# A change to a kernel

A Trainium2 kernel in raw Bass. Each change is traced through the code before it is run; then its result is given, and at the end why.

## The inputs

From the reference program:

~~~python
kernel_name = 'mk_vit_tower_cls_d1_tok_img768_r4_59e121'
~~~

The reference program's inputs, by name, type and shape:

~~~text
x: float32 [4, 3, 512, 192]
cls_tok: float32 [1, 1, 192]
L0_tok_freq_bands: float32 [6]
L0_tok_W: float32 [192, 6912]
L0_attn_norm1_w: float32 [192]
L0_attn_norm2_w: float32 [192]
L0_attn_wq: float32 [192, 512]
L0_attn_wk: float32 [192, 512]
L0_attn_wv: float32 [192, 192]
L0_attn_wo: float32 [192, 192]
L0_attn_bo: float32 [192]
L0_attn_u_param: float32 [8, 64]
L0_attn_v_param: float32 [8, 64]
L0_attn_w_pos: float32 [8, 64, 32]
L0_attn_w1: float32 [192, 384]
L0_attn_b1: float32 [384]
L0_attn_w2: float32 [384, 192]
L0_attn_b2: float32 [192]
L0_ffn_W1_w: float32 [192, 576]
L0_ffn_W1_b: float32 [576]
L0_ffn_W2_w: float32 [192, 192]
L0_ffn_W2_b: float32 [192]
L0_ffn_r_w: float32 [192, 8]
L0_ffn_r_b: float32 [8]
L0_ffn_fc_w: float32 [8, 192, 768]
L0_ffn_fc_b: float32 [8, 768]
L0_ffn_proj_w: float32 [8, 768, 192]
L0_ffn_proj_b: float32 [8, 192]
L0_ffn_ln1_w: float32 [192]
L0_ffn_ln1_b: float32 [192]
L0_ffn_ln2_w: float32 [192]
L0_ffn_ln2_b: float32 [192]
~~~

## The kernel

This version passes the check below. Parts that the changes do not touch are left out, as marked.

~~~python
from contextlib import ExitStack
import math
import numpy as np
import concourse.bass as bass
from concourse import mybir
ALU = mybir.AluOpType
ACT = mybir.ActivationFunctionType
AX = mybir.AxisListType
F32 = mybir.dt.float32
F32R = mybir.dt.float32r
BF16 = mybir.dt.bfloat16
U32 = mybir.dt.uint32
B = 4
# ... lines 14 to 32 left out
VW = 32
# ... lines 34 to 49 left out
def embed_phase(nc, s):
# ... lines 51 to 70 left out
    with ExitStack() as ctx:
# ... lines 72 to 153 left out
        def _(dve):
# ... lines 155 to 240 left out
            def image(b, first=False, more=True):
                for g in range(NE):
# ... lines 243 to 248 left out
                    elif more:
# ... lines 250 to 253 left out
                    elif more:
# ... lines 255 to 444 left out
def norm_phase(nc, s, tag, src, center=True, scaled=None, weighted=None, weight_cols=None, early=()):
# ... lines 446 to 454 left out
    with ExitStack() as ctx:
# ... lines 456 to 491 left out
        def _(pe):
# ... lines 493 to 506 left out
            def hand_back(gr):
                for n in range(G4 * NK * gr, G4 * NK * gr + G4 * NK):
                    w, k = order[n]
                    pe.wait_ge(inverted, gr * NK + k + 1)
                    if n >= SPREAD:
                        done = [order[m][1] for m in range(n - SPREAD + 1)]
                        before = done[-1]
                        pe.wait_ge(weighted_done if kinds[before] == "weighted" else scaled_done, done.count(before))
# ... lines 515 to 534 left out
                act.wait_ge(set_done, 1 + G4 + NK)
                act.wait_ge(var_done, gr + 1)
                for k, kind in enumerate(kinds):
                    act.activation(root[:, gr, k, :], var[gr], ACT.Sqrt, bias=bias[:, k:k + 1],
                                   scale=1.0 + EPS if kind == "weighted" and scaled is not None else 1.0).then_inc(root_done, 1)
        @block.vector
        def _(dve):
            def invert(gr):
                for k in range(NK):
                    dve.wait_ge(root_done, gr * NK + k + 1)
                    dve.reciprocal(root[:, gr, k, :], root[:, gr, k, :]).then_inc(inverted, 1)
            dve.memset(mean_w[:, :], 1.0 / D).then_inc(mean_set, 1)
            if center:
                for w in range(WINS):
                    dve.wait_ge(mean_done, w + 1)
                    dve.tensor_tensor(win(c_of, w), win(src, w), both(mean[w % 2]), ALU.subtract).then_inc(centered, 1)
            invert(0)
            if weighted is not None:
                dve.wait_ge(weight_in, 16)
            for n, (w, k) in enumerate(order):
                if n == G4 * NK // 2:
                    invert(1)
                dve.wait_ge(spread, n + 1)
                if kinds[k] == "weighted":
                    for c in range(2):
                        out = dve.scalar_tensor_tensor(out=win(weighted, w)[:, c, :], in0=win(c_of, w)[:, c, :],
                                                       scalar=weight[:, c:c + 1], in1=rows[n % SPREAD],
                                                       op0=ALU.mult, op1=ALU.mult)
                    out.then_inc(weighted_done, 1)
                else:
                    if center:
                        dve.wait_ge(squared, w + 1)
                    if weighted is not None:
                        dve.wait_ge(weighted_done, w + 1)
                    dve.tensor_tensor(win(scaled, w), win(c_of, w), both(rows[n % SPREAD]), ALU.mult).then_inc(scaled_done, 1)
def attention_phase(nc, s):
    ROWS, NTILE, PAIRS = s.SROWS, N // s.SROWS, H1 // 2
    NG, NU2 = H1 * NTILE, H1 * NTILE // 2
    AHEAD, LAG = 8, 4
    RT, MR, TT, RING = 4, 8, 8, s.RING
    RW = 32 + G4
    TERMS = (("hi", "hi"), ("lo", "hi"), ("hi", "lo"))
    row_of = lambda h: 32 * (h // G4) + h % G4
    head_of = lambda g: G4 * (g // (G4 * NTILE)) + g % G4
# ... lines 579 to 600 stand in the diff
    BANK = [bank for step in STEPS for bank, job in zip(BANKS, step) if job]
    jobs_at = lambda u: [JOBS.index(job) if job else None for job in STEPS[u]]
    NJ, NHI = len(JOBS), 20
    nth = lambda n: BANK[:n].count(BANK[n])
    per_image = {bank: BANK.count(bank) for bank in BANKS}
    OF_BEFORE = [n for n, (kind, a, i) in enumerate(JOBS) if kind == "project" or (kind, a, i) in (("keys", 1, 3), ("values", 1, 1))]
    OF_NEXT = [n for n, (kind, a, i) in enumerate(JOBS) if (kind in "qk" and a < 2) or kind == "p"]
    START = [("p", 0, 0), ("p", 0, 1), ("p", 1, 0), ("p", 1, 1), ("q", 0, 0), ("q", 0, 1), ("k", 0, 0), ("k", 0, 1),
             ("q", 1, 0), ("q", 1, 1), ("k", 1, 0), ("k", 1, 1)]
    NS = len(START)
    START_BANKS = (7, 0, 1, 2, 3, 6)
    def out_counts(b, *jobs):
        last = {}
        for before, n in sorted((job[3] if len(job) > 3 else 0, JOBS.index(job[:3])) for job in jobs):
            last[BANK[n]] = per_image[BANK[n]] * (b + before) + nth(n) + 1
        return [(job_out[bank], count) for bank, count in last.items()]
    hi_before = lambda n: sum(kind in "qkp" for kind, _, _ in JOBS[:n])
    ended = lambda b, *job: NS + NJ * b + JOBS.index(job) + 1
    sem = lambda n: s.sem(f"a_{n}")
    job_out = {bank: sem(f"job_out{bank}") for bank in BANKS}
    (table_set, pad_set, row_set, image_in, job_done, start_out, hi_done, rest1, part2, part3) = (
        sem("table_set"), sem("pad_set"), sem("row_set"), sem("image_in"), sem("job_done"), sem("start_out"), sem("hi_done"),
        sem("rest1"), sem("part2"), sem("part3"))
    stacked = [sem(f"stacked{i}") for i in range(2)]
    (pos_done, pos_out_a, pos_out_d, scores_done, biased, exp_done, total_inv, weighed, flipped, put_a, put_d) = (
        sem("pos_done"), sem("pos_out_a"), sem("pos_out_d"), sem("scores_done"), sem("biased"), sem("exp_done"),
        sem("total_inv"), sem("weighed"), sem("flipped"), sem("put_a"), sem("put_d"))
    (row_scored, row_biased, row_exp, row_inv, row_weighed, row_flipped, row_put, row_q_set, passed) = (
        sem("row_scored"), sem("row_biased"), sem("row_exp"), sem("row_inv"), sem("row_weighed"), sem("row_flipped"),
        sem("row_put"), sem("row_q_set"), sem("passed"))
    stored, bias_in = [sem(f"stored{i}") for i in range(RING)], [sem(f"bias_in{i}") for i in range(MR)]
    with ExitStack() as ctx:
        sb = lambda n, sh, dt=F32: ctx.enter_context(nc.sbuf_tensor(f"a_{n}", sh, dt))
        wq, wk, wv, wqpos, wo, bo = s.wq, s.wk, s.wv, s.wqpos, s.wo, s.bo
        table = sb("table", [3 * NPOS, PADL], BF16)
        h1 = sb("h1", [DC + 1, 2, PADL])
        v = sb("v", [ROWS, NTILE, H1 * VW])
        v_mask, v_last = sb("v_mask", [RW, H1 * VW]), sb("v_last", [RW, H1 * VW])
        q = {part: sb(f"q_{part}", [128, PAIRS, PADL], F32R) for part in ("hi", "lo")}
        k = {part: sb(f"k_{part}", [128, PAIRS, PADL + 2], F32R) for part in ("hi", "lo")}
        parts = sb("parts", [128, 2, 3, PADL], BF16)
        rest = sb("rest", [128, PADL])
        qpos = sb("qpos", [3 * NPOS, H1, PADL], BF16)
# ... lines 644 to 662 left out
        def _(sp):
            sp.dma_start(v_mask[:, :], s.d["a_vmask"]).then_inc(table_set, 16)
            def stack(i, hg):
                sp.wait_ge(part3, i * 2 + hg + 1)
                stand_alone(sp, passed)
                if not isinstance(i, int) or i:
                    sp.wait_ge(pos_done, i * NG - NG + hg * (NG // 2) + NG // 2)
                    stand_alone(sp, passed)
                    sp.wait_ge(row_q_set, i * 2 - 1)
# ... lines 672 to 693 left out
            def image(b, first, more):
                for u in range(NU2):
                    for g in (2 * u + AHEAD, 2 * u + AHEAD + 1):
                        if g < NG:
                            store(b, g, first)
                        elif more:
# ... lines 700 to 702 left out
                        elif more:
# ... lines 704 to 708 left out
            stack(0, 0)
            stack(0, 1)
            for g in range(AHEAD):
                store(0, g, True)
                if g >= LAG:
                    load(0, g - LAG, True)
            image(0, True, True)
            with sp.Fori(1, B - 1) as b:
                image(b, False, True)
            image(B - 1, False, False)
        @block.gpsimd
        def _(pool):
            pool.memset(bias[:, :, L:PADL], -BIG).then_inc(pad_set, 1)
            pool.memset(k["hi"][:, :, PADL:PADL + 2].bitcast(F32), 0.0).then_inc(pad_set, 1)
            pool.memset(k["lo"][:, :, PADL:PADL + 2].bitcast(F32), 0.0).then_inc(pad_set, 1)
            pool.memset(on[:, :, L:PADL], 0.0).then_inc(pad_set, 1)
            pool.memset(lastT[:, :], 0.0).then_inc(pad_set, 1)
            pool.wait_ge(pad_set, 9)
            pool.memset(row_qpos[:, :, :], 0.0).then_inc(row_set, 1)
            pool.wait_ge(row_set, 1)
            pool.memset(row_bias[:, :], 0.0).then_inc(row_set, 1)
            pool.memset(row_q[:, :, :, :].bitcast(F32), 0.0).then_inc(row_set, 1)
            pool.wait_ge(row_set, 3)
            pool.memset(row_bias[:, L:PADL], -BIG).then_inc(row_set, 1)
            pool.wait_ge(pad_set, 9)
            pool.wait_ge(row_set, 4)
            def third_part(i, hg):
                pool.wait_ge(rest1, i * 4 + hg * 2 + 2)
                pool.wait_ge(part2, i * 2 + hg + 1)
                stand_alone(pool, passed)
                pool.tensor_tensor(parts[:, hg, 2, :], rest[:, :], parts[:, hg, 1, :], ALU.subtract).then_inc(part3, 1)
            def load_image(i, first):
                if not first:
                    pool.wait_ge(job_done, ended(i - 1, "v_last", 0, 0))
                pool.tensor_copy(h1[:, :, :], s.h1T[:, :, bass.ds(i, 1), :].rearrange("p c b n -> p c (b n)")).then_inc(image_in, 1)
            def last_positions(b, first):
                pool.wait_ge(stacked[0], 16 * 3 * G4 * (b + 1))
                pool.wait_ge(stacked[1], 16 * 3 * G4 * (b + 1))
                if not first:
                    pool.wait_ge(job_done, ended(b - 1, "row_position", 0, 0))
                stand_alone(pool, passed)
                for h in range(H1):
                    out = pool.tensor_copy(row_qpos[:, h, row_of(h):row_of(h) + 1], qpos[:, h, L - 1:L])
# ... lines 752 to 758 stand in the diff
                stand_alone(pool, passed)
                for p in range(PAIRS):
                    for i, part in enumerate(("hi", "lo")):
                        out = pool.tensor_scalar(row_q[:, p, i, row_of(2 * p):row_of(2 * p) + 2], head_mask[:, :],
                                                 q[part][:, p, L - 1:L].bitcast(F32), 1.0, ALU.mult, ALU.mult)
                out.then_inc(row_q_set, 1)
            def image(b, first, more):
                for u in range(NU2):
                    for g in (2 * u, 2 * u + 1):
                        pool.wait_ge(total_inv, b * NG + g + 1)
# ... lines 769 to 775 stand in the diff
                        pool.wait_ge(image_in, b + 1)
# ... lines 777 to 785 stand in the diff
                        pool.wait_ge(row_weighed, b + 1)
                    if more and u == 9:
                        third_part(b + 1, 0)
                    if more and u == 14:
                        third_part(b + 1, 1)
            third_part(0, 0)
            third_part(0, 1)
            image(0, True, True)
            with pool.Fori(1, B - 1) as b:
                image(b, False, True)
            image(B - 1, False, False)
        @block.tensor
        def _(pe):
            def product(i, kind, a, w, bank):
                wt = {"p": wqpos, "q": wq, "k": wk}[kind]
                for c in range(2):
                    rows = DC + c
                    x = s.h1T[0:rows, c, bass.ds(i, 1), window(w)].rearrange("p b n -> p (b n)")
                    mm = pe.matmul(s.bank[bank][:, 0:HALF], wt[0:rows, c, 128 * a:128 * a + 128], x, start=c == 0, stop=c == 1)
                return mm
            def value_rows(b, t0, t1, bank):
                pe.wait_ge(image_in, b + 1)
                for t in range(t0, t1):
                    for c in range(2):
                        mm = pe.matmul(s.bank[bank][:, (t - t0) * H1 * VW:(t - t0 + 1) * H1 * VW],
                                       h1[0:DC + c, c, ROWS * t:ROWS * t + ROWS], wv[0:DC + c, c, :], start=c == 0, stop=c == 1)
                return mm
            def last_value_row(bank):
                for c in range(2):
                    mm = pe.matmul(s.bank[bank][0:RW, 0:H1 * VW], h1[0:DC + c, c, L - 1:L].broadcast_to([DC + c, RW]),
                                   wv[0:DC + c, c, :], start=c == 0, stop=c == 1)
                return mm
            def last_keys(b, hg, t, bank):
                g = hg * (NG // 2) + G4 * t
                pe.wait_ge(weighed, b * NG + g + G4)
                stand_alone(pe, passed)
                return pe.matmul(s.bank[bank][32 * hg:32 * hg + G4, 0:ROWS],
                                 scores[:, g % TT:g % TT + G4, L - 1:L].rearrange("p g n -> p (g n)"), s.ident[:, :],
                                 start=True, stop=True)
            def values(b, hg, w, bank):
                pe.wait_ge(put_a, b * (NG // 2) + hg * (NG // 4) + (w + 1) * (NG // 8))
                pe.wait_ge(put_d, b * (NG // 2) + hg * (NG // 4) + (w + 1) * (NG // 8))
                for jb in range(NTILE):
                    for n in range(G4):
                        h = hg * G4 + n
                        pe.matmul(s.bank[bank][VW * n:VW * n + VW, 0:2 * ROWS], v[:, jb, VW * h:VW * h + VW],
                                  probsT[:, n, jb, 2 * ROWS * w:2 * ROWS * (w + 1)], start=jb == 0, stop=False, skip_group_check=True)
                return pe.matmul(s.bank[bank][:, 0:2 * ROWS], v_last[:, 128 * hg:128 * hg + 128],
                                 lastT[:, 2 * ROWS * w:2 * ROWS * (w + 1)], start=False, stop=True,
                                 skip_group_check=True)
            def row_position(bank):
                for h in range(H1):
                    mm = pe.matmul(s.bank[bank][0:RW, 0:HALF], row_qpos[:, h, :], table[:, 0:HALF], start=h == 0, stop=h == H1 - 1)
                return mm
            def row_values(b, bank):
                pe.wait_ge(row_put, b + 1)
                for hg in range(2):
# ... lines 843 to 847 left out
                    mm = pe.matmul(s.bank[bank][:, hg:hg + 1], v_last[:, 128 * hg:128 * hg + 128],
                                   row_scores[:, L - 1:L], start=False, stop=True, skip_group_check=True)
                return mm
            def project(c, w, bank):
# ... lines 852 to 855 left out
            def wait_out(b, *jobs, own=None):
                for out, count in out_counts(b, *jobs):
                    if own is None or out is not job_out[own]:
                        pe.wait_ge(out, count)
            def run(b, of, n):
# ... lines 861 to 864 left out
                elif kind == "keys":
                    mm = last_keys(of, a, i, bank)
                elif kind == "values":
                    made = [("keys", a, 2 * i, -(n in OF_BEFORE)), ("keys", a, 2 * i + 1, 0)]
                    if (a, i) == (0, 0):
                        made += [("v", 0, 2), ("v", 2, 4), ("v_last", 0, 0)]
                    wait_out(b, *made, own=bank)
                    mm = values(of, a, i, bank)
                elif kind == "project":
                    wait_out(b, ("values", 1, 1, 0), ("values", 0, 1, -1), ("row_values", 0, 0, -1), own=bank)
                    mm = project(a, i, bank)
                elif kind == "v":
                    mm = value_rows(of, a, i, bank)
                elif kind == "v_last":
                    mm = last_value_row(bank)
                elif kind == "row_position":
                    pe.wait_ge(row_q_set, b * 2 + 1)
                    mm = row_position(bank)
                else:
                    mm = row_values(b, bank)
                mm.then_inc(job_done, 1)
            def job(b, n, first, more):
                if n is None:
                    return
                bank = BANK[n]
                pe.wait_ge(job_out[bank], per_image[bank] * b + nth(n))
                if (first and n in OF_BEFORE) or (not more and n in OF_NEXT):
                    pe.wait_ge(job_done, NS + NJ * b + n)
                    pe.sem_inc(job_out[bank], 1)
                    pe.sem_inc(job_done, 1)
                    return
                if bank != 7:
                    pe.wait_ge(biased, b * NG + 2 * AT[n] + (1 if bank == 0 else 2))
                run(b, b + (n in OF_NEXT) - (n in OF_BEFORE), n)
            def position(b, g, first):
                i0, h = ROWS * tile_of(g), head_of(g)
                if g >= 1 or not first:
                    if g % 2:
                        pe.wait_ge(pos_out_a, b * (NG // 2) + g // 2 + 1)
                    else:
                        pe.wait_ge(pos_out_d, b * (NG // 2) + g // 2)
                if g % (NG // 2) == 0:
                    pe.wait_ge(stacked[g // (NG // 2)], 16 * 3 * G4 * (b + 1))
                for w in range(2):
                    mm = pe.matmul(s.bank[4 + w][:, 0:HALF], qpos[:, h, i0:i0 + ROWS], table[:, window(w)], start=True, stop=True)
                mm.then_inc(pos_done, 1)
            def score(b, u, first):
                p, i0 = pair_of(u), ROWS * tile_of(2 * u)
                if u or not first:
# ... lines 914 to 920 stand in the diff
                for w in range(2):
                    for n, (q_part, k_part) in enumerate(TERMS):
                        for e in range(2):
                            rows = slice(DK1 * e, DK1 * e + DK1)
                            mm = pe.matmul(s.bank[2 * e + w][:, 0:HALF + 1], q[q_part][rows, p, i0:i0 + ROWS],
                                           k[k_part][rows, p, w * HALF:w * HALF + HALF + 1], start=n == 0, stop=n == 2)
                            if w == 1 and n == 2:
                                mm.then_inc(scores_done, 1)
            def score_row(b):
                pe.wait_ge(biased, b * NG + 2 * 8 + 1)
                pe.wait_ge(row_q_set, b * 2 + 2)
                wait_out(b, ("k", 3, 0), ("k", 3, 1))
                stand_alone(pe, passed)
                for w in range(2):
                    for p in range(PAIRS):
                        for n, (q_part, k_part) in enumerate(TERMS):
                            mm = pe.matmul(s.bank[w][0:RW, 0:HALF + 1], row_q[:, p, ("hi", "lo").index(q_part), :],
                                           k[k_part][:, p, w * HALF:w * HALF + HALF + 1], start=p == n == 0, stop=p == PAIRS - 1 and n == 2)
                mm.then_inc(row_scored, 1)
            def flip(b, g, first):
                pe.wait_ge(weighed, b * NG + g + 1)
                if g % 2:
# ... lines 943 to 949 stand in the diff
                                      s.ident[:, :])
# ... lines 951 to 957 stand in the diff
                                      s.ident[0:RW, 0:RW])
                mm.then_inc(row_flipped, 1)
            def step(b, u, first, more):
                in_own, in_even, in_odd = jobs_at(u)
                def ahead(g):
                    if g < NG:
                        position(b, g, False)
                    elif more:
                        position(b + 1, g - NG, False)
                def behind(g):
                    if g >= 0:
                        flip(b, g, first)
# ... lines 970 to 976 stand in the diff
                ahead(2 * u + AHEAD)
                job(b, in_even, first, more)
                job(b, in_odd, first, more)
                ahead(2 * u + AHEAD + 1)
                behind(2 * u - 1)
                if u == 8:
                    score_row(b)
            def image(b, first, more):
                for u in range(NU2):
                    step(b, u, first, more)
            def finish(b):
                flip(b - 1, NG - 2, False)
                flip(b - 1, NG - 1, False)
                for n in OF_BEFORE:
                    pe.wait_ge(job_out[BANK[n]], per_image[BANK[n]] * b + nth(n))
                    if BANK[n] != 7:
                        pe.wait_ge(biased, b * NG)
                    run(b, b - 1, n)
            for n, (kind, a, w) in enumerate(START):
                if n >= len(START_BANKS):
                    pe.wait_ge(start_out, n - len(START_BANKS) + 1)
                product(0, kind, a, w, START_BANKS[n % len(START_BANKS)]).then_inc(job_done, 1)
            pe.wait_ge(table_set, 17)
            for g in range(AHEAD):
                position(0, g, True)
            pe.wait_ge(start_out, NS)
            image(0, True, True)
            with pe.Fori(1, B - 1) as b:
                image(b, False, True)
            image(B - 1, False, False)
            finish(B)
        @block.scalar
        def _(act):
            def take(b, i, count, hi_count, kind, a, w, bank, first):
                act.wait_ge(job_done, count)
                if kind == "p":
                    if not first:
                        act.wait_ge(stacked[a], 16 * 3 * G4 * i)
                    act.copy(parts[:, a, 0, window(w)], s.bank[bank][:, 0:HALF]).then_inc(hi_done, 1)
                    if w:
                        act.wait_ge(rest1, i * 4 + a * 2 + 2)
                        act.copy(parts[:, a, 1, :], rest[:, :]).then_inc(part2, 1)
                else:
# ... lines 1020 to 1025 left out
            def job(b, n, first, more):
                if n is None or (first and n in OF_BEFORE) or (not more and n in OF_NEXT):
                    return
                kind, a, i = JOBS[n]
                bank, out, count = s.bank[BANK[n]], job_out[BANK[n]], NS + NJ * b + n + 1
                if kind in "qkp":
                    take(b, b + (n in OF_NEXT), count, NS + NHI * b + hi_before(n), kind, a, i, BANK[n], first and n not in OF_NEXT)
                elif kind == "values":
                    act.wait_ge(job_done, count)
                    act.copy(on[:, a, 2 * ROWS * i:2 * ROWS * (i + 1)], bank[:, 0:2 * ROWS]).then_inc(out, 1)
                elif kind == "v" and a == 0:
                    act.wait_ge(job_done, count)
                    act.copy(v[:, a:i, :], bank[:, 0:(i - a) * H1 * VW].rearrange("p (t n) -> p t n", t=i - a)).then_inc(out, 1)
                elif kind == "row_position":
                    act.wait_ge(job_done, count)
                    act.copy(row_bias[:, REACH:REACH + HALF], bank[0:RW, 0:HALF]).then_inc(out, 1)
                elif kind == "row_values":
                    act.wait_ge(job_done, count)
                    act.copy(on[:, :, L - 1:L], bank[:, 0:2].unsqueeze(2)).then_inc(out, 1)
            def position_out(b, g, first):
                act.wait_ge(pos_done, b * NG + g + 1)
                if g >= RT or not first:
                    act.wait_ge(stored[(g - RT) % RING], 16 * (b * (NG // RING) + (g - RT) // RING + 1))
                act.copy(halves(pos[:, g % RT, :]), psum2(2)).then_inc(pos_out_a, 1)
            def weigh(b, g):
                act.wait_ge(biased, b * NG + g + 1)
                act.activation(scores[:, g % TT, :], scores[:, g % TT, :], ACT.Exp, bias=least[:, g % TT:g % TT + 1], scale=-1.0,
                               accum_out=total[:, g % TT:g % TT + 1]).then_inc(exp_done, 1)
            def weigh_row(b):
                act.wait_ge(row_biased, b + 1)
                act.activation(row_scores[:, :], row_scores[:, :], ACT.Exp, bias=row_least[:, :], scale=-1.0,
                               accum_out=row_total[:, :]).then_inc(row_exp, 1)
            def put(b, g, first):
                act.wait_ge(flipped, b * NG + g + 1)
                if g == NG // 2 or g == NG // 2 + 2 * G4:
                    act.wait_ge(job_done, ended(b, "values", 0, (g - NG // 2) // (2 * G4)))
                elif not first and g == 0:
                    act.wait_ge(job_done, ended(b - 1, "values", 1, 0))
                elif not first and g == 2 * G4:
                    act.wait_ge(job_done, ended(b, "values", 1, 1))
                i0 = ROWS * tile_of(g)
                act.copy(probsT[:, g % G4, :, i0:i0 + ROWS], s.bank[FLIP].rearrange("p (j n) -> p j n", j=NTILE)).then_inc(put_a, 1)
            def put_row(b):
                act.wait_ge(row_flipped, b + 1)
# ... lines 1070 to 1076 stand in the diff
                if 2 * u + AHEAD < NG:
                    position_out(b, 2 * u + AHEAD, first)
                elif more:
                    position_out(b + 1, 2 * u + AHEAD - NG, False)
                if u:
# ... lines 1082 to 1090 stand in the diff
                for u in range(NU2):
                    step(b, u, first, more)
            act.wait_ge(pad_set, 9)
            act.wait_ge(row_set, 4)
            for n, (kind, a, w) in enumerate(START):
                take(0, 0, n + 1, n, kind, a, w, START_BANKS[n % len(START_BANKS)], True)
            for g in range(0, AHEAD, 2):
                position_out(0, g, True)
            image(0, True, True)
            with act.Fori(1, B - 1) as b:
                image(b, False, True)
            image(B - 1, False, False)
            put(B - 1, NG - 2, False)
            act.wait_ge(job_done, NS + NJ * B + 2)
            act.copy(on[:, 1, 2 * ROWS:N], s.bank[7][:, 0:2 * ROWS]).then_inc(job_out[7], 1)
        @block.vector
        def _(dve):
            dve.tensor_copy(table[:, :], s.raw_table).then_inc(table_set, 1)
            dve.memset(head_mask[0:DK1, 0:1], 1.0).then_inc(pad_set, 1)
            dve.memset(head_mask[0:DK1, 1:2], 0.0).then_inc(pad_set, 1)
            dve.memset(head_mask[DK1:128, 0:1], 0.0).then_inc(pad_set, 1)
            dve.memset(head_mask[DK1:128, 1:2], 1.0).then_inc(pad_set, 1)
            dve.wait_ge(pad_set, 9)
            dve.wait_ge(row_set, 4)
            def take(i, hi_count, kind, a, w, bank, out, first):
                dve.wait_ge(hi_done, hi_count + 1)
                if kind == "p":
                    if a:
                        dve.wait_ge(part3, i * 2 + 1)
                    elif not first:
                        dve.wait_ge(part3, i * 2)
                    dve.tensor_tensor(rest[:, window(w)], s.bank[bank][:, 0:HALF], parts[:, a, 0, window(w)], ALU.subtract).then_inc(rest1, 1)
                    dve.wait_ge(rest1, i * 4 + a * 2 + w + 1)
                    dve.sem_inc(out, 1)
                else:
                    t = q if kind == "q" else k
                    dve.tensor_tensor(t["lo"][:, a, window(w)], s.bank[bank][:, 0:HALF], t["hi"][:, a, window(w)].bitcast(F32),
                                      ALU.subtract).then_inc(out, 1)
            def project_out(b, c, w, count, bank):
                dve.wait_ge(job_done, count)
                y = s.yT[:, c, bass.ds(b, 1), window(w)].rearrange("p b n -> p (b n)")
                dve.scalar_tensor_tensor(out=y, in0=s.bank[bank][0:DC, 0:HALF], scalar=bo[:, c:c + 1], in1=y,
                                         op0=ALU.add, op1=ALU.add).then_inc(job_out[bank], 1)
            def keys_out(hg, t, count, bank):
                dve.wait_ge(job_done, count)
                rows = slice(32 * hg, 32 * hg + G4)
                dve.tensor_copy(lastT[rows, ROWS * t:ROWS * t + ROWS], s.bank[bank][rows, 0:ROWS]).then_inc(job_out[bank], 1)
            def job(b, n, first, more):
# ... lines 1139 to 1142 left out
                count = NS + NJ * b + n + 1
                if kind in "qkp":
                    take(b + (n in OF_NEXT), NS + NHI * b + hi_before(n), kind, a, i, bank, out, False)
                elif kind == "keys":
                    keys_out(a, i, count, bank)
                elif kind == "project":
                    project_out(b - 1, a, i, count, bank)
                elif kind == "v" and a:
                    dve.wait_ge(job_done, count)
                    dve.tensor_copy(v[:, a:i, :], s.bank[bank][:, 0:(i - a) * H1 * VW].rearrange("p (t n) -> p t n", t=i - a)).then_inc(out, 1)
                elif kind == "v_last":
                    dve.wait_ge(job_done, count)
                    dve.tensor_tensor(v_last[:, :], s.bank[bank][0:RW, 0:H1 * VW], v_mask[:, :], ALU.mult).then_inc(out, 1)
            def position_out(b, g, first):
                dve.wait_ge(pos_done, b * NG + g + 1)
                if g >= RT or not first:
                    dve.wait_ge(stored[(g - RT) % RING], 16 * (b * (NG // RING) + (g - RT) // RING + 1))
                dve.tensor_copy(halves(pos[:, g % RT, :]), psum2(2)).then_inc(pos_out_d, 1)
            def add_bias(b, g, first):
                dve.wait_ge(scores_done, b * NG + g + 1)
                dve.wait_ge(bias_in[g % MR], 16 * (b * (NG // MR) + g // MR + 1))
                if g >= TT or not first:
                    dve.wait_ge(flipped, b * NG + g - TT + 1)
                stand_alone(dve, passed)
                dve.tensor_tensor_reduce(halves(scores[:, g % TT, :]), psum2(g % 2), halves(bias[:, g % MR, :]), -1.0 / 8, BIG, ALU.add,
                                         ALU.min, least[:, g % TT:g % TT + 1]).then_inc(biased, 1)
            def add_bias_row(b, first):
                dve.wait_ge(row_scored, b + 1)
                for out, count in out_counts(b, ("row_position", 0, 0)):
                    dve.wait_ge(out, count)
                if not first:
                    dve.wait_ge(job_done, ended(b - 1, "row_values", 0, 0))
                stand_alone(dve, passed)
                dve.tensor_tensor_reduce(halves(row_scores[:, :]), psum2(0, RW), halves(row_bias[:, :]), -1.0 / 8, BIG, ALU.add,
                                         ALU.min, row_least[:, :]).then_inc(row_biased, 1)
            def put(b, g, first):
                dve.wait_ge(flipped, b * NG + g + 1)
                i0 = ROWS * tile_of(g)
                dve.tensor_copy(probsT[:, g % G4, :, i0:i0 + ROWS], s.bank[FLIP].rearrange("p (j n) -> p j n", j=NTILE)).then_inc(put_d, 1)
            def invert(b, g):
                dve.wait_ge(exp_done, b * NG + g + 1)
                dve.reciprocal(inv[:, g % TT:g % TT + 1], total[:, g % TT:g % TT + 1]).then_inc(total_inv, 1)
            def step(b, u, first, more):
# ... lines 1186 to 1196 stand in the diff
                invert(b, 2 * u)
                job(b, in_even, first, more)
                job(b, in_odd, first, more)
                if 2 * u + AHEAD + 1 < NG:
                    position_out(b, 2 * u + AHEAD + 1, first)
                elif more:
                    position_out(b + 1, 2 * u + AHEAD + 1 - NG, False)
                if u:
# ... lines 1205 to 1210 stand in the diff
                for u in range(NU2):
                    step(b, u, first, more)
            for n, (kind, a, w) in enumerate(START):
                take(0, n, kind, a, w, START_BANKS[n % len(START_BANKS)], start_out, True)
            for g in range(1, AHEAD, 2):
                position_out(0, g, True)
            image(0, True, True)
# ... lines 1218 to 1229 stand in the diff
        sem("w_hi"), sem("w_lo"), sem("x_hi"), sem("x_lo"))
    up_done, gelu_done, hidden_hi, hidden_lo, down_done, added, summed = (
        sem("up_done"), sem("gelu_done"), sem("hidden_hi"), sem("hidden_lo"), sem("down_done"), sem("added"), sem("summed"))
    MC = FF1 // 128
    EVEN = HALF - HALF % 2
    TERMS = ((0, 0), (0, 1), (1, 0))
    span = lambda w: slice(0, EVEN) if w % 2 == 0 else slice(EVEN, PADL)
    width = lambda w: EVEN if w % 2 == 0 else PADL - EVEN
    with ExitStack() as ctx:
        sb = lambda n, sh, dt=F32: ctx.enter_context(nc.sbuf_tensor(f"m_{n}", sh, dt))
        w1, w2, b2 = s.m_w1[0:DC + 1], s.m_w2[:], s.m_b2
        w1_parts, w2_parts = sb("w1_parts", [DC + 1, 2, 2, FF1], F32R), sb("w2_parts", [128, 2, MC, D], F32R)
        x = sb("x", [DC + 1, 2, 2, B, PADL], F32R)
        whole = sb("whole", [128, 2, MC, PADL - EVEN])
        hidden = sb("hidden", [128, 2, 2, MC, PADL - EVEN], F32R)
        block = ctx.enter_context(nc.Block(no_gpsimd_drain=True))
        @block.tensor
        def _(pe):
            def up(w):
                if w == 0:
                    pe.wait_ge(w_lo, 1)
                pe.wait_ge(x_lo, w // 2 + 1)
                if w >= 2:
                    pe.wait_ge(gelu_done, (w - 1) * MC)
                for m in range(MC):
                    for n, (pw, px) in enumerate(TERMS):
                        for c in range(2):
                            mm = pe.matmul(s.bank[3 * (w % 2) + m][:, 0:width(w)],
                                           w1_parts[0:DC + c, pw, c, 128 * m:128 * m + 128],
                                           x[0:DC + c, px, c, w // 2, span(w)], start=n == c == 0, stop=n == 2 and c == 1)
                    mm.then_inc(up_done, 1)
            def down(w):
                if w == 0:
                    pe.wait_ge(w_lo, 2)
                pe.wait_ge(hidden_lo, w + 1)
                if w >= 1:
                    pe.wait_ge(added, 2 * w)
                for c in range(2):
                    for m in range(MC):
                        for n, (pw, ph) in enumerate(TERMS):
                            mm = pe.matmul(s.bank[6 + c][0:DC, 0:width(w)], w2_parts[:, pw, m, DC * c:DC * c + DC],
                                           hidden[:, w % 2, ph, m, 0:width(w)], start=m == n == 0,
                                           stop=m == MC - 1 and n == 2)
# ... lines 1273 to 1328 left out
def channel_attention_phase(nc, s):
    sem = lambda n: s.sem(f"c_{n}")
    (set_done, image_in, qk_done, qk_out, gram_done, masked, exp_done, inverted, weighed, turned, turned_out,
     v_done, v_out, o_done, o_out, stored, flipped, flipped_out, out_done, added) = (
        sem("set_done"), sem("image_in"), sem("qk_done"), sem("qk_out"), sem("gram_done"),
# ... lines 1334 to 1338 left out
    with ExitStack() as ctx:
# ... lines 1340 to 1366 left out
        def _(pe):
            pe.sem_inc(o_out, 2)
            with pe.Fori(0, B) as b:
                pe.wait_ge(image_in, b + 1)
# ... lines 1371 to 1441 left out
        def _(dve):
            dve.memset(z[DC:DC + 1, :, :], 1.0).then_inc(set_done, 1)
            dve.memset(o[:, :, :, L:PADL], 0.0).then_inc(set_done, 1)
            with dve.Fori(0, B) as b:
                dve.wait_ge(set_done, 2)
                dve.tensor_copy(z[0:DC, :, :], s.yT[:, :, bass.ds(b, 1), :].rearrange("p c b n -> p c (b n)")).then_inc(image_in, 1)
# ... lines 1448 to 1546 left out
def experts_phase(nc, s):
# ... lines 1548 to 1561 left out
    with ExitStack() as ctx:
# ... lines 1563 to 1658 left out
        def _(act):
# ... lines 1660 to 1671 left out
            def image(b, more):
                for k in range(TOPK):
# ... lines 1674 to 1683 left out
                    elif more:
# ... lines 1685 to 1692 left out
        def _(dve):
# ... lines 1694 to 1727 left out
            def image(b, more):
                for k in range(TOPK):
# ... lines 1730 to 1735 left out
                    elif more:
# ... lines 1737 to 1938 left out
~~~

## The check

Each version is built for the chip and then run in the instruction-level simulator with its race detector on. The run must end, and the outputs must be finite and agree with the reference within bounds. A version can fail by a data race, a semaphore race, a deadlock, NaN or inf, wrong values, a read of memory that it has not written, or a refusal by the build. The simulator fills memory that was never written with NaN and refuses most reads of bytes that still belong to an earlier tile.

## Change 1, to the kernel above

~~~diff
--- before.py
+++ after.py
@@ -579,22 +579,23 @@
     tile_of = lambda g: g % (G4 * NTILE) // G4
     pair_of = lambda u: 2 * (u // (2 * NTILE)) + u % 2
     STEPS = [
-        (("keys", 1, 3), ("q", 2, 0), None),
-        (("values", 1, 1), ("q", 2, 1), None),
-        (("project", 0, 0), ("k", 2, 0), ("project", 0, 1)),
-        (("project", 1, 0), ("keys", 0, 0), ("project", 1, 1)),
-        (("v", 0, 2), ("v", 2, 4), ("v_last", 0, 0)),
-        (("keys", 0, 1), ("values", 0, 0), ("k", 2, 1)),
-        (("q", 3, 0), ("q", 3, 1), ("keys", 0, 2)),
-        (("k", 3, 0), ("k", 3, 1), ("row_position", 0, 0)),
-        (("p", 0, 0), None, ("p", 0, 1)),
-        (("keys", 0, 3), ("values", 0, 1), ("q", 0, 0)),
-        (("q", 0, 1), ("k", 0, 0), ("keys", 1, 0)),
-        (("k", 0, 1), ("row_values", 0, 0), ("q", 1, 0)),
-        (("q", 1, 1), None, ("keys", 1, 1)),
-        (("values", 1, 0), ("p", 1, 0), None),
-        (("p", 1, 1), ("k", 1, 0), ("keys", 1, 2)),
-        (("k", 1, 1), None, None)]
+        (None, ("q", 2, 0), ("q", 2, 1)),
+        (("keys", 1, 3), ("k", 2, 0), ("k", 2, 1)),
+        (("values", 1, 1), ("v", 0, 2), ("v", 2, 4)),
+        (("project", 0, 0), ("keys", 0, 0), ("v_last", 0, 0)),
+        (("project", 0, 1), ("q", 3, 0), None),
+        (("project", 1, 0), ("q", 3, 1), ("keys", 0, 1)),
+        (("project", 1, 1), ("values", 0, 0), ("k", 3, 0)),
+        (("k", 3, 1), ("row_position", 0, 0), ("keys", 0, 2)),
+        (("p", 0, 0), ("p", 0, 1), None),
+        (("q", 0, 0), None, ("keys", 0, 3)),
+        (("values", 0, 1), ("q", 0, 1), None),
+        (("k", 0, 0), ("k", 0, 1), ("keys", 1, 0)),
+        (("p", 1, 0), ("p", 1, 1), None),
+        (("q", 1, 0), ("q", 1, 1), ("keys", 1, 1)),
+        (("values", 1, 0), ("row_values", 0, 0), ("k", 1, 0)),
+        (("k", 1, 1), None, ("keys", 1, 2))]
+    ROW_TURN = 13
     BANKS = (7, 0, 2)
     JOBS = [job for step in STEPS for job in step if job]
     AT = [u for u, step in enumerate(STEPS) for job in step if job]
@@ -752,7 +753,7 @@
                 out.then_inc(row_q_set, 1)
             def last_queries(b, first):
                 pool.wait_ge(start_out, NS)
-                for out, count in out_counts(b, ("q", 3, 0), ("q", 3, 1), ("keys", 0, 2)):
+                for out, count in out_counts(b, ("q", 2, 1), ("q", 3, 1), ("project", 1, 0)):
                     pool.wait_ge(out, count)
                 if not first:
                     pool.wait_ge(row_scored, b)
@@ -769,7 +770,7 @@
                         stand_alone(pool, passed)
                         pool.tensor_scalar(scores[:, g % TT, :], scores[:, g % TT, :], inv[:, g % TT:g % TT + 1], 1.0, ALU.mult,
                                            ALU.mult).then_inc(weighed, 1)
-                    if u in (2, 5, 9):
+                    if u in (2, 5, 6, 9, 10):
                         pool.wait_ge(weighed, b * NG + 2 * u + 2)
                     if u == 2:
                         load_image(b, first)
@@ -777,9 +778,10 @@
                     if u == 5:
                         last_positions(b, first)
                         pool.wait_ge(row_q_set, b * 2 + 1)
-                    if u == 7:
+                    if u == 6:
                         last_queries(b, first)
-                    if u == 9:
+                        pool.wait_ge(row_q_set, b * 2 + 2)
+                    if u == 10:
                         pool.wait_ge(row_inv, b + 1)
                         stand_alone(pool, passed)
                         pool.tensor_scalar(row_scores[:, :], row_scores[:, :], row_recip[:, :], 1.0, ALU.mult, ALU.mult).then_inc(row_weighed, 1)
@@ -914,7 +916,7 @@
                     pe.wait_ge(biased, b * NG + 2 * u)
                 if u == 9:
                     pe.wait_ge(row_biased, b + 1)
-                made = [job for job in STEPS[u - 1][1:] if job] if u else []
+                made = [job if u else job + (-1,) for job in STEPS[u - 1][1:] if job and (u or not first)]
                 if u % (2 * NTILE) < 2 and (p >= 2 or not first):
                     made += [(kind, p, w, -(p < 2)) for kind in "qk" for w in range(2)]
                 wait_out(b, *made)
@@ -943,7 +945,7 @@
                     pe.wait_ge(put_a, b * (NG // 2) + g // 2 + 1)
                 elif g or not first:
                     pe.wait_ge(put_d, b * (NG // 2) + g // 2)
-                if g == 18:
+                if g == 2 * ROW_TURN - 2:
                     pe.wait_ge(row_put, b + 1)
                 for jb in range(NTILE):
                     mm = pe.transpose(s.bank[FLIP][:, ROWS * jb:ROWS * jb + ROWS], scores[:, g % TT, ROWS * jb:ROWS * jb + ROWS],
@@ -951,7 +953,7 @@
                 mm.then_inc(flipped, 1)
             def flip_row(b):
                 pe.wait_ge(row_weighed, b + 1)
-                pe.wait_ge(put_d, b * (NG // 2) + 9)
+                pe.wait_ge(put_d, b * (NG // 2) + ROW_TURN - 1)
                 stand_alone(pe, passed)
                 for jb in range(NTILE):
                     mm = pe.transpose(s.bank[FLIP][:, RW * jb:RW * jb + RW], row_scores[:, ROWS * jb:ROWS * jb + ROWS],
@@ -970,7 +972,7 @@
                     elif not first:
                         flip(b - 1, g + NG, False)
                 score(b, u, first)
-                if u == 10:
+                if u == ROW_TURN:
                     flip_row(b)
                 job(b, in_own, first, more)
                 behind(2 * u - 2)
@@ -1070,7 +1072,7 @@
                 act.copy(rowT[:, :, :], s.bank[FLIP][:, 0:NTILE * RW].rearrange("p (j n) -> p j n", j=NTILE)).then_inc(row_put, 1)
             def step(b, u, first, more):
                 in_own, in_even, in_odd = jobs_at(u)
-                if u == 10:
+                if u == ROW_TURN:
                     put_row(b)
                 weigh(b, 2 * u)
                 job(b, in_own, first, more)
@@ -1082,9 +1084,9 @@
                     put(b, 2 * u - 2, first)
                 elif not first:
                     put(b - 1, NG - 2, False)
+                weigh(b, 2 * u + 1)
                 job(b, in_even, first, more)
                 job(b, in_odd, first, more)
-                weigh(b, 2 * u + 1)
                 if u == 8:
                     weigh_row(b)
             def image(b, first, more):
@@ -1186,11 +1188,7 @@
                 in_own, in_even, in_odd = jobs_at(u)
                 add_bias(b, 2 * u, first)
                 add_bias(b, 2 * u + 1, first)
-                if u:
-                    invert(b, 2 * u - 1)
-                elif not first:
-                    invert(b - 1, NG - 1)
-                if u == 9:
+                if u == 10:
                     dve.wait_ge(row_exp, b + 1)
                     dve.reciprocal(row_recip[:, :], row_total[:, :]).then_inc(row_inv, 1)
                 job(b, in_own, first, more)
@@ -1205,6 +1203,7 @@
                     put(b, 2 * u - 1, first)
                 elif not first:
                     put(b - 1, NG - 1, False)
+                invert(b, 2 * u + 1)
                 if u == 8:
                     add_bias_row(b, first)
             def image(b, first, more):
@@ -1218,12 +1217,11 @@
             with dve.Fori(1, B - 1) as b:
                 image(b, False, True)
             image(B - 1, False, False)
-            invert(B - 1, NG - 1)
             put(B - 1, NG - 1, False)
             end = NS + NJ * B
             keys_out(1, NTILE - 1, end + 1, 7)
             for n in range(4):
-                project_out(B - 1, n // 2, n % 2, end + 3 + n, (7, 2)[n % 2])
+                project_out(B - 1, n // 2, n % 2, end + 3 + n, 7)
 def mlp_phase(nc, s):
     sem = lambda n: s.sem(f"m_{n}")
     w_hi, w_lo, x_hi, x_lo = (
~~~

### Trace

1. The diff, hunk by hunk.
   - `STEPS` is reordered over banks 7, 0, 2, and `ROW_TURN = 13` is added. `JOBS`, `BANK`, `AT` and every count derived from them move.
   - Pool: `last_queries` gets new `out_counts`, moves from u 7 to 6 and gains a `row_q_set` wait. The row scaling moves from u 9 to 10.
   - PE: `score` also waits for step 15's jobs of the previous image. The row flip moves from step 10 to 13.
   - ACT: `put_row` moves to 13, and `weigh(2u+1)` goes before the even and odd jobs.
   - DVE: `invert(2u+1)` moves to the end of its own step, and the row reciprocal to step 10. The tail uses bank 7 for all four projections.

2. Sizes. There are 16 rows of `STEPS`, so `NU2` is 16 and `NG` is 32; `H1` is 8, `NTILE` is 4 and `PAIRS` is 4. The old rows hold 2+2+3+3+3+3+3+3+2+3+3+3+2+2+3+1 = 41 jobs. The new rows hold 2+3+3+3+2+3+3+3+2+2+2+3+2+3+3+2 = 41. The q, k and p jobs number 8+8+4 = 20, which agrees with `NHI`.

3. Does the tail still match? `OF_BEFORE` is now indices 2, 5, 8, 11, 13, 16: keys(1,3), values(1,1) and four projections, all bank 7, nth 0 to 5. `finish` issues them in that order, so `end + 1`, `end + 2` and `end + 3 + n` match the DVE and ACT waits. `project_out(..., 7)` reads the bank actually written. This part is consistent.

4. Step 15 now puts keys(1,2) in bank 2. Does score(0) of the next image overwrite it? `made = [job if u else job + (-1,) ...]` yields `("keys",1,2,-1)`, and `out_counts` gives `per_image[2] * (b - 1) + nth + 1`. That covers bank 2. For the first image the list is empty, as no image ran before. Closed.

5. Does the new inverse order stall? In step u, DVE does `add_bias` for 2u and 2u+1 first. ACT does `weigh(2u+1)` after `put(2u-2)`, whose flip needs weighed 2u-1. DVE's final `invert(2u+1)` then finds `exp_done` at 2u+2. At step 0 no earlier inverse is missing, since each step finishes its own. No cycle appears here.

6. The row chain: Pool at u=6 waits for q(2,1) of step 0 and for q(3,1) and project(1,0) of step 5, all issued earlier. `row_q_set` reaches 2b+2 before step 8's `score_row`. ACT's `weigh_row` ends step 8, the DVE reciprocal opens step 10, and Pool scales at u=10. At step 13 `put_d` must be 16b+12, which is `put(23)` at the end of DVE step 12; PE flips 23 in its step 12. `flip(24)` waits for `row_put`. Row_values runs in step 14 after that. The chain advances.

7. Are the moved keys and values safe in their slots? keys(0,3) reads scores g 12 to 15 at step 9. The overwriting `add_bias(20)` waits for `scores_done` 21 from step 10, after that matmul; the skill states that matmuls complete in program order. values(0,0) at step 6 follows project(1,1) in `JOBS`, and ACT's copy into `on` waits for its `job_done`, so old readers of `on` have finished. These close.

8. The remaining user of banks 0 and 1 is `score_row`, run at `if u == 8` after that step's jobs. It writes `s.bank[w][0:RW, 0:HALF + 1]`, w = 0 and 1. The old step 8 was `("p",0,0), None, ("p",0,1)`: bank 0 free, second p job in bank 2. The new row is `(("p", 0, 0), ("p", 0, 1), None)`, so p(0,1), index 23, is produced into bank 0 immediately before. Does something order its readers ahead of `score_row`?

9. The readers are ACT's `act.copy(parts[:, a, 0, window(w)], s.bank[bank][:, 0:HALF])` and then DVE's `dve.tensor_tensor(rest[:, window(w)], s.bank[bank][:, 0:HALF], ...)`, which waits for `hi_done`. Only after that subtraction does `dve.sem_inc(out, 1)` raise `job_out[0]`.
   - `score_row` waits for `biased >= 32b + 17`, met by `add_bias(16)` at the start of DVE step 8, before the p(0,1) subtraction.
   - `row_q_set >= 2b + 2` comes from Pool u=6.
   - `wait_out(b, ("k", 3, 0), ("k", 3, 1))` covers k(3,0), bank 2, step 6, and k(3,1), bank 7, step 7. Neither is bank 0, and both precede index 23.

10. Could an instruction between the job and `score_row` supply the order? `ahead(25)` calls `position(b, 25)`, which waits for `pos_out_a >= 16b + 13`: ACT's `position_out(24)`, before ACT's even job. `behind(15)` calls `flip(15)`, which waits for weighed 16 and `put_a >= 16b + 8`: ACT's `put(14)`, also before ACT's even job. The body of `stand_alone` is not printed; its argument is only `passed`, and no printed line ties that to `job_out[0]`. The wait for p(0,1) does exist in score(9), through `STEPS[8][1:]`, but score(9) comes after `score_row`.

11. For b=0, step 8, PE may therefore start the w=0 matmuls into bank 0, partitions 0 to RW-1, while ACT or DVE still reads partitions 0 to 127 of it. The Trainium skill (the PSUM page) says a TensorE write and a ScalarE or VectorE access to one bank and quadrant at once is a collision which the hardware does not arbitrate. If the write lands first, the low part of p is also wrong.

12. Weighing. Steps 3 to 7 found counts that agree and no stall before step 8. The missing order in bank 0 is structural and recurs in every image but the last: it depends on no drawn input. Wrong values could follow, but the unordered write and read come first. The forecast is a race in PSUM bank 0 between `score_row` and the evacuation of p(0,1).

Verdict before the run: it fails with a data race (chance of passing: 5 in 100).

### Result

The version deadlocked.

~~~text
DeadlockException: Deadlock detected!
simulate(): machine quiescent with 25 timeline(s) still parked — deadlock:
  Core 0: DVE waits for PE, PE waits for PL, PL waits for DVE.
  The program has branches, so an instruction said to be still to come may never run.
  Core 0: DVE is stuck at I-7800 (TensorCopy, kernel.py:1154): a_job_done (Sem186) is 18 and must be >= 20. PE I-4087 (Matmult, kernel.py:812) would add 1, but comes 3 instructions after I-4084, where PE is stuck; 122 more instructions would add to it.
  Core 0: PE is stuck at I-4084 (Matmult, kernel.py:812): a_image_in (Sem185) is 0 and must be >= 1. PL I-3402 (TensorCopy, kernel.py:744) would add 1, but comes 2 instructions after I-3399, where PL is st
~~~

## Trying a fix

DVE is parked on `v(2,4)` of image 0: NS 12 plus index 7 plus 1 gives the 20, against 18. PE is parked in `value_rows` for `v(0,2)`, on `a_image_in` 0 against 1. The message is cut at Pool, but `load_image` follows both scalings of u 2, and g 5 needs `total_inv` 6. `invert(b, 2 * u + 1)` gives it only after DVE's `v(2,4)` copy. Moving the v jobs from step 4 to step 2, with that late inverse, closes the ring. A repair can load earlier: u 1 needs only `total_inv` 4, given in DVE step 1, and keeps the new job order. The wait on `weighed` moves too. The bank 0 race of trace steps 9 and 10 remains behind it, so `score_row` must also wait for p(0,1).

~~~diff
--- before.py
+++ after.py
@@ -771,7 +771,7 @@
                         pool.tensor_scalar(scores[:, g % TT, :], scores[:, g % TT, :], inv[:, g % TT:g % TT + 1], 1.0, ALU.mult,
                                            ALU.mult).then_inc(weighed, 1)
-                    if u in (2, 5, 6, 9, 10):
+                    if u in (1, 5, 6, 9, 10):
                         pool.wait_ge(weighed, b * NG + 2 * u + 2)
-                    if u == 2:
+                    if u == 1:
                         load_image(b, first)
                         pool.wait_ge(image_in, b + 1)
@@ -932,5 +932,5 @@
                 pe.wait_ge(biased, b * NG + 2 * 8 + 1)
                 pe.wait_ge(row_q_set, b * 2 + 2)
-                wait_out(b, ("k", 3, 0), ("k", 3, 1))
+                wait_out(b, ("k", 3, 0), ("k", 3, 1), ("p", 0, 1))
                 stand_alone(pe, passed)
                 for w in range(2):
~~~

Pool now copies `h1` before DVE enters its step 2 jobs. The previous image's `v_last` job, the last reader of `h1`, is in step 3 and stays awaited. The p(0,1) wait needs only ACT and DVE jobs of step 8, which do not need `score_row`; in the last image PE raises that count itself. Counts for the other moved jobs agree. The risk is a left-out line of SP or `stand_alone`, so passing is likely. Chance of passing: 82 in 100.

The patched version passed the check.

The run confirms that the ring is gone and that no further fault stops the simulator; it was not run on a chip. The wait for p(0,1) is not proven, as no run tested it alone. The patch cures the fault and keeps the new job order. It gives up starting `score_row` during the evacuation of p(0,1). The forecast's "before DVE enters its step 2 jobs" is false: the copy may overlap DVE's wait for `v(2,4)`.

## Why change 1 failed

What decides is the rule in the code that each queue runs in order: a ring of queues, each waiting for a later instruction of the next, cannot advance. Before the change v stood in step 4. By then `invert(b, 2 * u - 1)` had opened step 3 on DVE, ahead of that step's jobs, so Pool could finish u=2 and load the image. That protected the v jobs; the inverse opening step 3 would not have protected them in step 2. A chip would hang too, since the Trainium skill's page on debugging hangs names unsatisfiable semaphore waits as a cause (not run).

The trace in hindsight. Step 5 went wrong. It closed with "No cycle appears here" after following `invert` only against `weigh` and `put`. It assumed that the DVE jobs between `invert(b, 2 * u)` and the moved `invert(b, 2 * u + 1)` needed nothing from Pool. It did not visit `load_image` at u=2 or `pe.wait_ge(image_in, b + 1)`, though the new `STEPS` move v from step 4 to step 2. Listing u=2 on the three queues would have shown the loop.

Step 6's "The chain advances" and step 12's claim of no stall before step 8 are therefore false for the version as changed. Pool never leaves u=2.

The counts in steps 2 and 3 hold: 41 jobs, and indices 2, 5, 8, 11, 13, 16. The bank 0 race of steps 8 to 11 is likely a real latent fault, as no printed wait orders the p(0,1) readers before `score_row`. The first run stopped before it and did not test it. The patched version adds that wait, so its pass does not show what would happen without it.

To carry over. When a job moves to an earlier step, or something it needs moves to a later place, write out that step for every engine queue in issue order, with the producers that stand behind its jobs, in that step or a later one. Then follow each wait to its increment, including waits inside helpers such as `value_rows`.
